# Windowed attention with layer norm, then attention over tree-routed leaf networks

A Trainium2 kernel in raw Bass, and a series of changes to it. Each change is traced through the code, then its result is given.

`window_attention` runs units `u = 2 * b + g`, one group of eight heads of one batch each, and every unit has 64 steps. The tensor engine forms scores into PSUM, and the scalar and vector engines reduce them to row maxima. The work that follows for a unit (window scores, two exponentials, weights, weighted values, totals, division) is issued by `late` one or two units afterwards at fixed step lags. The lists in `JOBS` interleave projections, transposes and the output product, while `sp` moves data and `pool` does residue splits, divisions and constants. Semaphores with running counts order the engines; `leaf_attention` is built in the same manner on the result `x1`.

## The inputs

The reference program's inputs, by name, type and shape:

~~~text
L0_attn_x: float32 [8, 1024, 256]
L0_attn_Wq: float32 [256, 256]
L0_attn_Wk: float32 [256, 256]
L0_attn_Wv: float32 [256, 256]
L0_attn_Wo: float32 [256, 256]
L0_ffn_q_node_w: float32 [15, 256]
L0_ffn_q_node_b: float32 [15]
L0_ffn_q_w1: float32 [16, 256, 64]
L0_ffn_q_b1: float32 [16, 64]
L0_ffn_q_w2: float32 [16, 64, 256]
L0_ffn_q_b2: float32 [16, 256]
L0_ffn_k_node_w: float32 [15, 256]
L0_ffn_k_node_b: float32 [15]
L0_ffn_k_w1: float32 [16, 256, 64]
L0_ffn_k_b1: float32 [16, 64]
L0_ffn_k_w2: float32 [16, 64, 256]
L0_ffn_k_b2: float32 [16, 256]
L0_ffn_v_node_w: float32 [15, 256]
L0_ffn_v_node_b: float32 [15]
L0_ffn_v_w1: float32 [16, 256, 64]
L0_ffn_v_b1: float32 [16, 64]
L0_ffn_v_w2: float32 [16, 64, 256]
L0_ffn_v_b2: float32 [16, 256]
~~~

## The kernel

This version passes the check below. Parts that the changes do not touch are left out, as marked.

~~~python
from contextlib import ExitStack
import concourse.bass as bass
from concourse import mybir
from concourse.alu_op_type import AluOpType as ALU
ACT = mybir.ActivationFunctionType
F32 = mybir.dt.float32
F32R = mybir.dt.float32r
BF16 = mybir.dt.bfloat16
P = 128
LN_EPS = 1e-5
B, S, C = 8, 1024, 256
HEADS, DH = 16, 16
WIN = 64
HALO = WIN // 2
QT = S // P
NBLK = S // WIN
GH = 8
DV = DH + 1
XPAD = HALO + S + (P - HALO)
VT = XPAD // P
KPAD = HALO + S + HALO
STEPS = GH * QT
SPLIT_ROWS = 6 * DH
ROWS = SPLIT_ROWS + 3
JOBS = {
    0: ["m", "V0", "V1", "T0", "T1", "q0", "q1", "k0", "k1", "d0", "V2", "V3", "V4", "S0", "X0", "X1"],
    1: ["m", "X2", "X3", "q0", "T0", "T1", "q1", "k0", "k1", "d0", "O0", "O1", "O2", "O3"],
}
PROJ = "qkd"
WIN_LAG, TOTAL_LAG, PAIR_LAG = 9, 18, 19
EXP_LAGS = 10, 11, 12, 13
WEIGHT_LAGS = 13, 14
PV_LAGS = 15, 16
STACK_INC = 16 * 6
def present(kind, b, g):
    u = 2 * b + g
    return {
        "m": 1 <= u <= 2 * B,
        "T": 2 <= u <= 2 * B + 1,
        "q": 0 <= u + 1 < 2 * B, "k": 0 <= u + 1 < 2 * B, "d": 0 <= u + 1 < 2 * B,
        "X": b + 1 < B,
        "V": 0 <= b < B, "S": 0 <= b < B,
        "O": 1 <= b <= B,
    }[kind]
def counted(kinds, b, g, j):
# ... lines 46 to 54 left out
def before(kinds, b, g, j):
    if isinstance(b, int):
        return counted(kinds, b, g, j)
    return counted(kinds, 2, g, j) + (b - 2) * (counted(kinds, 3, 0, 0) - counted(kinds, 2, 0, 0))
ALL_JOBS = "mTqkXVSO"
SPLIT_JOBS = "mTqkX"
def wait(eng, sem, value):
    if isinstance(value, int) and value <= 0:
        return
    eng.wait_ge(sem, value)
def alone(eng):
    eng.nop(nofuse=True)
def wait_alone(eng, sem, value):
    if not isinstance(value, int) or value > 0:
        eng.wait_ge(sem, value)
        alone(eng)
def window_attention(nc, x, w_q, w_k, w_v, w_o, x1):
    with ExitStack() as ctx:
        def sb(name, shape, dt=F32):
            return ctx.enter_context(nc.sbuf_tensor(name, shape, dt))
        def psum(name, shape):
            return ctx.enter_context(nc.psum_tensor(name, shape, F32))
        def sem(name):
            return ctx.enter_context(nc.semaphore(name))
# ... lines 79 to 160 left out
        def x_tiles(t, b):
            return t[bass.ds(b, 1), :, :].rearrange("o (t p) c -> p (o t) c", p=P)
        def batches(eng, unit):
            unit(-1, 0)
            unit(-1, 1)
            unit(0, 0)
            unit(0, 1)
            unit(1, 0)
            unit(1, 1)
            with eng.Fori(2, B - 1) as b:
                unit(b, 0)
                unit(b, 1)
            unit(B - 1, 0)
            unit(B - 1, 1)
            unit(B, 0)
            unit(B, 1)
        def has(b, lo, hi):
            return (lo <= b < hi) if isinstance(b, int) else lo <= 2 and hi > 6
        def has_scores(b):
            return not isinstance(b, int) or 0 <= b < B
        def job_at(step, lag):
            s = step - 1 - lag
            return s // 4 if s >= 0 and s % 4 == 0 else None
        def jobs(b, g, step, lag):
            j = job_at(step, lag)
            if j is not None and j < len(JOBS[g]):
                name = JOBS[g][j]
                bb = b if isinstance(b, int) else 2
                if present(name[0], bb, g):
                    yield j, name[0], int(name[1:] or 0)
        def late(b, g, step, lag):
            u = 2 * b + g
            for age in (2, 1):
                if isinstance(b, int) and not 0 <= u - age < 2 * B:
                    continue
                drain = 3 if isinstance(b, int) and u - age == 2 * B - 1 and lag >= PV_LAGS[0] else 0
                for h in range(GH):
                    if QT * h + lag + drain == step + STEPS * (age - 1):
                        yield u - age, (g - age) % 2, h
        @block.sync
        def _(sp):
            for i, w in enumerate((w_q, w_k, w_v, w_o)):
                sp.dma_start(w_raw[:, i], w.rearrange("(a p) n -> p a n", p=P)).then_inc(s_w, 16)
            def unit(b, g):
                u = 2 * b + g
                if g == 1 and has(b, -1, 0):
                    wait_alone(sp, s_const, 17)
                if not isinstance(b, int) or 1 <= u <= 2 * B:
                    wait_alone(sp, s_mparts, u)
                    for part in range(3):
                        row = SPLIT_ROWS + part
                        sp.dma_start(q_stack[1 - g][row:row + 1, :, :],
                                     m_parts[:, part, :]).then_inc(s_mrow, 16)
                if g == 0 and has(b, -1, 0):
                    sp.dma_start(x_in[:], x_tiles(x, 0)).then_inc(s_x, 16)
                if g == 0 and has(b, 2, B + 1):
                    store(b - 2)
                    wait_alone(sp, s_store, 16 * (b - 1))
                if g == 0 and has(b, 0, B - 1):
                    wait_alone(sp, s_jmm, before(ALL_JOBS, b, 0, 0))
                    sp.dma_start(x_in[:], x_tiles(x, b + 1)).then_inc(s_x, 16)
                if g == 1 and has(b, 0, B):
                    values(b, 1)
                if g == 1 and isinstance(b, int) and b == B:
                    residual(b)
                for h in range(GH):
                    if g == 1 and h == 0 and has(b, 1, B):
                        residual(b)
                    if g == 0 and h == 6 and has(b, 0, B):
                        values(b, 0)
                    if not isinstance(b, int) or 0 <= u + 1 < 2 * B:
                        load_stack(b, g, h)
            def residual(b):
                wait_alone(sp, s_jmm, before(ALL_JOBS, b, 1, JOBS[1].index("X3") + 1))
                sp.dma_start(y[:], x_tiles(x, b - 1)).then_inc(s_xres, 16)
            def values(b, g):
                wait_alone(sp, s_jdone, before(ALL_JOBS, b, 0, JOBS[0].index("V4")) + 1)
                wait_alone(sp, s_pv, GH * (2 * b + g - 1))
                hs = slice(GH * g, GH * g + GH)
                sp.dma_start(v_win[g][:, 0::2], v_tiles[:, 0:VT - 1, hs]).then_inc(s_vwin[g], 16)
                sp.dma_start(v_win[g][0:64, 1::2], v_tiles[64:P, 0:VT - 1, hs]).then_inc(s_vwin[g], 16)
                sp.dma_start(v_win[g][64:P, 1::2], v_tiles[0:64, 1:VT, hs]).then_inc(s_vwin[g], 16)
            def load_stack(b, g, h):
                u = 2 * b + g
                n = 1 - g
                if h == 0:
                    wait_alone(sp, s_parts, 5 * (u + 2))
                    wait_alone(sp, s_twice, 5 * (u + 2))
                wait_alone(sp, s_win, GH * (u - 1) + h + 1)
                wait_alone(sp, s_diff, STEPS * u + QT * (h + 1))
                rows = slice(DH * h, DH * h + DH)
                half = SPLIT_ROWS // 2
                for parts, stack, cols in ((q_parts, q_stack[n], slice(0, S)),
# ... lines 254 to 259 left out
                    for i, src in enumerate(sources):
                        sp.dma_start(stack[half * i:half * i + half, h, cols], src).then_inc(s_stack[h], 16)
            def store(b):
                wait_alone(sp, s_norm, QT * (b + 1))
                sp.dma_start(x_tiles(x1, b), y[:]).then_inc(s_store, 16)
# ... lines 265 to 268 left out
        def _(pool):
            n = 0
            def const(ins):
                nonlocal n
                n += 1
                ins.then_inc(s_const, 1)
            const(nc.gpsimd.memset(ident[:], 0.0))
            const(nc.gpsimd.memset(window[:], 1.0))
            pool.wait_ge(s_const, 2)
            const(nc.gpsimd.affine_select(out=ident[:], in_=ident[:], compare_op=ALU.not_equal, fill=1.0,
                                          base=0, pattern=[[-1, P]], channel_multiplier=1))
            const(nc.gpsimd.affine_select(out=window[:], in_=window[:], compare_op=ALU.is_ge, fill=0.0,
                                          base=0, pattern=[[-1, WIN]], channel_multiplier=1))
            pool.wait_ge(s_const, 4)
            const(nc.gpsimd.affine_select(out=window[:], in_=window[:], compare_op=ALU.is_ge, fill=0.0,
                                          base=WIN - 1, pattern=[[1, WIN]], channel_multiplier=-1))
            const(nc.gpsimd.memset(ones[:], 1.0))
            const(nc.gpsimd.memset(neg_half[:], -0.5))
            for g in (0, 1):
                const(nc.gpsimd.memset(k_stack[g][0:ROWS, :, 0:HALO], 0.0))
                const(nc.gpsimd.memset(k_stack[g][0:ROWS, :, HALO + S:KPAD], 0.0))
            pool.wait_ge(s_const, 11)
            for g in (0, 1):
                const(nc.gpsimd.memset(k_stack[g][SPLIT_ROWS:ROWS, :, HALO:HALO + S], 1.0))
            pool.wait_ge(s_const, 13)
            const(nc.gpsimd.memset(v_tiles[:, :, :, DH:DV], 1.0))
            pool.wait_ge(s_const, 14)
            const(nc.gpsimd.memset(v_tiles[0:HALO, 0, :, DH:DV], 0.0))
            pool.wait_ge(s_const, 15)
            const(nc.gpsimd.memset(v_tiles[HALO:64, VT - 1, :, DH:DV], 0.0))
            assert n == 16
            pool.wait_ge(s_const, 16)
            nc.gpsimd.memset(v_tiles[64:P, VT - 1, :, DH:DV], 0.0).then_inc(s_const, 1)
            pool.wait_ge(s_const, 17)
            def unit(b, g):
                u = 2 * b + g
                if g == 0 and has(b, 2, B + 1):
                    spread(b - 2)
                for s in range(STEPS):
                    for j, kind, i in jobs(b, g, s, 3):
                        if kind == "m":
                            pool.wait_ge(s_jdone, before(ALL_JOBS, b, g, j) + 1)
                            wait(pool, s_mrow, 48 * (u - 1))
                            alone(pool)
                            nc.gpsimd.tensor_copy(m_parts[:, 1, :], m_rest[:]).then_inc(s_mmid, 1)
                            pool.wait_ge(s_mmid, u)
                            nc.gpsimd.tensor_tensor(m_parts[:, 2, :], m_rest[:], m_parts[:, 1, :],
                                                    ALU.subtract).then_inc(s_mparts, 1)
                        if kind in PROJ:
                            k = before(PROJ, b, g, j)
                            parts = {"q": q_parts, "k": k_parts, "d": d_parts}[kind]
                            low = 3 if kind == "q" else 1
                            cols = slice(512 * i, 512 * i + 512)
                            pool.wait_ge(s_mid, k + 1)
                            nc.gpsimd.tensor_tensor(parts[:, low, cols], rest[:], parts[:, 2, cols],
                                                    ALU.subtract).then_inc(s_parts, 1)
                    for w, o, h in late(b, g, s, PAIR_LAG):
                        if h % 2:
                            pair(b, g, w, h // 2)
                    if s == QT * (GH - 1) + PAIR_LAG - STEPS and g == 1 and has(b, 0, B):
                        pool.wait_ge(s_jdone, before(ALL_JOBS, b, 1, 0))
                        wait(pool, s_tot, 2 * GH * b)
                        alone(pool)
                        nc.gpsimd.tensor_copy(v_sum[1][:], v_sum[0][:, GH:HEADS, :]).then_inc(s_vsum1, 1)
            def pair(b, g, w, p):
                k = 4 * w + p
                pool.wait_ge(s_inv, k + 1)
                if p == 0:
                    wait(pool, s_jdone, before(ALL_JOBS, b, g, JOBS[g].index("T1") + 1))
                t = total[:, p % 2].rearrange("p (a q) d -> p a q d", a=2)
                r = inv[:, p % 2].rearrange("p (a q) -> p a q", a=2).unsqueeze(3).to_broadcast([P, 2, QT, DH])
                dst = att[:, :, 32 * p:32 * p + 32].rearrange("p q (a d) -> p a q d", a=2)
                for a in (0, 1):
                    ins = nc.gpsimd.tensor_tensor(dst[:, a], t[:, a, :, 0:DH], r[:, a], ALU.mult)
                ins.then_inc(s_att, 1)
            def spread(b):
                pool.wait_ge(s_mv, QT * (b + 1))
                alone(pool)
                nc.gpsimd.tensor_scalar(var_eps[:], mean_var[:, :, 1], LN_EPS, None, ALU.add).then_inc(s_veps, 1)
                pool.wait_ge(s_veps, b + 1)
                nc.gpsimd.tensor_tensor(rstd[:], var_eps[:], neg_half[:], ALU.pow).then_inc(s_rstd, 1)
            batches(pool, unit)
            spread(B - 1)
        @block.tensor
        def _(pe):
            pe.wait_ge(s_const, 3)
            def three(out, l_hi, l_lo, r_hi, r_lo, first, last):
                for n, (l, r) in enumerate(((l_hi, r_hi), (l_lo, r_hi), (l_hi, r_lo))):
                    ins = nc.tensor.matmul(out, l, r, start=first and n == 0, stop=last and n == 2)
                return ins
            def job(b, g, j, kind, i, part):
                u = 2 * b + g
                if part == 0:
                    wait(pe, s_jdone, before(ALL_JOBS, b, g, j))
                    if JOBS[g][j - 1] == "d0":
                        wait(pe, s_kdiff, before("d", b, g, j))
                    if kind == "m":
                        pe.wait_ge(s_max, STEPS * u)
                        alone(pe)
                    if kind == "T":
                        pe.wait_ge(s_att, 4 * (u - 1))
                    if kind == "X":
                        pe.wait_ge(s_x, 16 * (b + 2))
# ... lines 372 to 394 left out
                    for t in range(VT):
                        ins = nc.tensor.matmul(p_job[:, 0:C].rearrange("p (h d) -> p h d", d=DH),
                                               ones[:].to_broadcast([P, P]),
                                               v_tiles[:, t, :, 0:DH], start=t == 0, stop=t == VT - 1)
                if kind == "O":
                    q = 2 * i + part
                    for c in (0, 1):
                        cols = slice(P * q, P * q + P)
                        ins = three(p_job[:, C * (q % 2):C * (q % 2) + C], at_hi[:, c, cols],
                                    at_lo[:, c, cols], w_hi[:, 3, c, :], w_lo[:, 3, c, :], c == 0, c == 1)
                if part == 1:
                    ins.then_inc(s_jmm, 1)
            def unit(b, g):
                cur = has_scores(b)
                u = 2 * b + g
                if g == 1 and has(b, -1, 0):
                    pe.wait_ge(s_wlo, 4)
                    pe.wait_ge(s_whi, 4)
                for s in range(STEPS):
                    if cur:
                        if s == 0:
                            scores(u, g, 0, s_diff)
                        if s + 1 < STEPS:
                            scores(u, g, s + 1, s_diff)
                        scores(u, g, s, s_half)
                    for part in (0, 1):
                        for j, kind, i in jobs(b, g, s, part):
                            if kind != "d":
                                job(b, g, j, kind, i, part)
                    for w, o, hh in late(b, g, s, WIN_LAG):
                        window_scores(w, o, hh)
                    for part in (0, 1):
                        for w, o, hh in late(b, g, s, PV_LAGS[part]):
                            weighted_values(w, o, hh, part)
            def scores(u, g, s, which):
# ... lines 430 to 432 left out
                if which is s_diff:
                    if q == 0:
                        pe.wait_ge(s_stack[h], STACK_INC * (u + 1))
                    wait(pe, s_above, k - 1)
                    nc.tensor.matmul(p_diff[s % 2][:], qs, d_stack[0:SPLIT_ROWS, h, :],
                                     start=True, stop=True).then_inc(s_diff, 1)
                else:
                    wait(pe, s_max, k - 1)
                    nc.tensor.matmul(p_half[s % 2][:], qs,
                                     k_stack[g][0:SPLIT_ROWS, h, HALO + S // 2:HALO + S],
                                     start=True, stop=True).then_inc(s_half, 1)
            def window_scores(w, o, h):
                k = GH * w + h
                if h == 0:
                    pe.wait_ge(s_mrow, 48 * (w + 1))
                wait(pe, s_ww, 2 * k)
                for i in range(NBLK):
                    cols = slice(WIN * i, WIN * i + WIN)
                    ins = nc.tensor.matmul(p_win[:, cols], k_stack[o][0:ROWS, h, WIN * i:WIN * i + P],
                                           q_stack[o][0:ROWS, h, cols], start=True, stop=True)
                ins.then_inc(s_win, 1)
            def weighted_values(w, o, h, part):
                k = GH * w + h
                pe.wait_ge(s_ww, 2 * k + part + 1)
                if h == 0:
                    pe.wait_ge(s_vwin[o], 24 * (w - o) + 48)
                if part == 0:
                    wait(pe, s_tot, k)
                for t in range(QT // 2 * part, QT // 2 * part + QT // 2):
                    ins = nc.tensor.matmul(p_pv[:, 2 * DV * t:2 * DV * t + 2 * DV].rearrange("p (n d) -> p n d", n=2),
                                           w_win[:, h % 2, P * t:P * t + P],
                                           v_win[o][:, 2 * t:2 * t + 2, h, :], start=True, stop=True)
                if part == 1:
                    ins.then_inc(s_pv, 1)
            batches(pe, unit)
        @block.scalar
        def _(act):
            act.wait_ge(s_w, 64)
            for w in range(4):
                nc.scalar.activation(w_hi[:, w], w_raw[:, w], ACT.Copy).then_inc(s_whi, 1)
            def job(b, g, j, kind, i):
                u = 2 * b + g
                if kind == "d":
                    act.wait_ge(s_kdiff, before("d", b, g, j) + 1)
                    nc.scalar.activation(d_parts[:, 0, :], k_diff, ACT.Copy).then_inc(s_dhi, 1)
                    return
                act.wait_ge(s_jmm, before(ALL_JOBS, b, g, j) + 1)
                if kind == "m":
                    wait(act, s_mrow, 48 * (u - 1))
                    nc.scalar.activation(m_parts[:, 0, :], p_job[0:64, 0:P], ACT.Copy,
                                         scale=-1.0).then_inc(s_jact, 1)
# ... lines 484 to 488 left out
                if kind in PROJ:
                    if kind == "q" and i == 0:
                        for h in range(GH):
                            wait(act, s_stack[h], STACK_INC * (u + 1))
                    parts = {"q": q_parts, "k": k_parts}[kind]
                    nc.scalar.activation(parts[:, int(kind == "q"), 512 * i:512 * i + 512], p_job[:],
# ... lines 495 to 497 left out
                if kind == "V":
                    if i == 0:
                        for o in (0, 1):
                            wait(act, s_vwin[o], 48 * b)
                    n = min(2, VT - 2 * i)
                    nc.scalar.activation(
# ... lines 504 to 506 left out
            def unit(b, g):
                cur = has_scores(b)
                u = 2 * b + g
                for s in range(STEPS):
                    if cur:
                        k = STEPS * u + s
                        act.wait_ge(s_diff, k + 1)
                        wait(act, s_max, k - 3)
                        nc.scalar.activation(above[:, s % 4], p_diff[s % 2][:], ACT.Relu).then_inc(s_above, 1)
                    for j, kind, i in jobs(b, g, s, 2):
                        if kind in SPLIT_JOBS + "Vd":
                            job(b, g, j, kind, i)
                    for j, kind, i in jobs(b, g, s, 4):
                        if kind in PROJ:
                            if kind == "d":
                                act.wait_ge(s_drest, before("d", b, g, j) + 1)
                            else:
                                act.wait_ge(s_jdone, before(ALL_JOBS, b, g, j) + 1)
                            parts = {"q": q_parts, "k": k_parts, "d": d_parts}[kind]
                            nc.scalar.activation(parts[:, 2, 512 * i:512 * i + 512], rest[:],
                                                 ACT.Copy).then_inc(s_mid, 1)
                    for n in range(4):
                        for w, o, h in late(b, g, s, EXP_LAGS[n]):
                            exponential(GH * w + h, n // 2, n % 2)
            def exponential(k, again, bank):
                cols = slice(512 * bank, 512 * bank + 512)
                if again:
                    act.wait_ge(s_e1, 2 * k + bank + 1)
                    nc.scalar.activation(p_win[:, cols], p_win[:, cols], ACT.Exp).then_inc(s_e2, 1)
                else:
                    act.wait_ge(s_win, k + 1)
                    nc.scalar.activation(p_win[:, cols], p_win[:, cols], ACT.Exp, scale=DH ** -0.5).then_inc(s_e1, 1)
            batches(act, unit)
        @block.vector
        def _(dve):
# ... lines 542 to 546 left out
            for w in range(4):
                dve.wait_ge(s_whi, w + 1)
                nc.vector.tensor_tensor(w_lo[:, w], w_raw[:, w], w_hi[:, w].bitcast(F32),
                                        ALU.subtract).then_inc(s_wlo, 1)
            def job(b, g, j, kind, i):
                u = 2 * b + g
# ... lines 553 to 560 left out
                if kind == "m":
                    wait(dve, s_mparts, u - 1)
                    nc.vector.scalar_tensor_tensor(m_rest[:], p_job[0:64, 0:P], -1.0, m_parts[:, 0, :],
                                                   ALU.mult, ALU.subtract).then_inc(s_jdone, 1)
# ... lines 565 to 573 left out
                if kind in "qk":
                    if kind == "k" and i == 0:
                        dve.wait_ge(s_kfirst, before("d", b, g, j) + 1)
                    wait(dve, s_parts, before(PROJ, b, g, j))
                    parts = {"q": q_parts, "k": k_parts}[kind]
                    nc.vector.tensor_tensor(rest[:], p_job[:], parts[:, int(kind == "q"), 512 * i:512 * i + 512],
# ... lines 580 to 582 left out
                if kind == "S":
                    wait(dve, s_vsum1, b)
                    nc.vector.tensor_copy(v_sum[0][:, :, 0:DH],
                                          p_job[:, 0:C].rearrange("p (h d) -> p h d", d=DH)).then_inc(s_jdone, 1)
                if kind == "O":
                    if i == 0:
                        dve.wait_ge(s_xres, 16 * b)
                    nc.vector.tensor_tensor(y[:, 2 * i:2 * i + 2].rearrange("p t c -> p (t c)"), p_job[:],
                                            y[:, 2 * i:2 * i + 2].rearrange("p t c -> p (t c)"),
                                            ALU.add).then_inc(s_jdone, 1)
                    for q in range(2 * i, 2 * i + 2):
                        dve.wait_ge(s_jdone, before(ALL_JOBS, b, g, j) + 1)
# ... lines 595 to 599 left out
            def normalise(b, q):
                dve.wait_ge(s_rstd, b + 1)
                nc.vector.tensor_scalar(y[:, q], y[:, q], mean_var[:, q, 0:1], rstd[:, q:q + 1],
                                        ALU.subtract, ALU.mult).then_inc(s_norm, 1)
            def unit(b, g):
                cur = has_scores(b)
                u = 2 * b + g
                for s in range(STEPS):
                    h, q = s // QT, s % QT
                    if cur:
                        k = STEPS * u + s
                        dve.wait_ge(s_above, k + 1)
                        dve.wait_ge(s_half, k + 1)
                        alone(dve)
                        nc.vector.tensor_tensor_reduce(
                            out=above[:, s % 4], in0=p_half[s % 2][:], in1=above[:, s % 4], scale=1.0, scalar=-3.0e38,
                            op0=ALU.add, op1=ALU.max, accum_out=row_max[g][:, s:s + 1]).then_inc(s_max, 1)
                    if g == 0 and has(b, 2, B + 1) and 1 <= s <= QT:
                        normalise(b - 2, s - 1)
                    for j, kind, i in jobs(b, g, s, 2):
                        if kind != "V":
                            job(b, g, j, kind, i)
                    for j, kind, i in jobs(b, g, s, 4):
                        if kind in PROJ:
                            dve.wait_ge(s_mid, before(PROJ, b, g, j) + 1)
                            parts = {"q": q_parts, "k": k_parts, "d": d_parts}[kind]
                            copy, of = (0, 1) if kind == "q" else (3, 2)
                            cols = slice(512 * i, 512 * i + 512)
                            nc.vector.tensor_copy(parts[:, copy, cols], parts[:, of, cols]).then_inc(s_twice, 1)
                    for n in (0, 1):
                        for w, o, hh in late(b, g, s, WEIGHT_LAGS[n]):
                            weights(GH * w + hh, hh, n)
                    for w, o, hh in late(b, g, s, TOTAL_LAG):
                        totals(b, w, o, hh)
                    for w, o, hh in late(b, g, s, PAIR_LAG):
                        if hh % 2:
                            k = GH * w + hh
                            dve.wait_ge(s_tot, k + 1)
                            nc.vector.reciprocal(inv[:, hh // 2 % 2],
                                                 total[:, hh // 2 % 2, :, DH]).then_inc(s_inv, 1)
            def weights(k, h, bank):
                cols = slice(512 * bank, 512 * bank + 512)
                dve.wait_ge(s_e2, 2 * k + bank + 1)
                wait(dve, s_pv, k - 1)
                nc.vector.scalar_tensor_tensor(
                    w_win[:, h % 2, cols].rearrange("p (i j) -> p i j", j=WIN),
                    p_win[:, cols].rearrange("p (i j) -> p i j", j=WIN), 1.0,
                    window[:].unsqueeze(1).to_broadcast([P, NBLK // 2, WIN]),
                    ALU.subtract, ALU.mult).then_inc(s_ww, 1)
            def totals(b, w, o, h):
                k = GH * w + h
                dve.wait_ge(s_pv, k + 1)
                if h % 2 == 0:
                    wait(dve, s_att, 4 * w + h // 2 - 1)
                if h == 0 and o == 0:
                    dve.wait_ge(s_jdone, before(ALL_JOBS, b, 1, 0))
                if h == 0 and o == 1:
                    dve.wait_ge(s_vsum1, b)
                bank = p_pv[:, 0:2 * QT * DV].rearrange("p (q n d) -> p q n d", n=2, d=DV)
                for n in (0, 1):
                    rows = slice(64 * n, 64 * n + 64)
                    ins = nc.vector.tensor_tensor(total[rows, h // 2 % 2, QT * (h % 2):QT * (h % 2) + QT, :],
                                                  bank[rows, :, n, :],
                                                  v_sum[o][rows, h, :].unsqueeze(1).to_broadcast([64, QT, DV]),
                                                  ALU.add)
                ins.then_inc(s_tot, 1)
            batches(dve, unit)
            for q in range(QT):
                normalise(B - 1, q)
NETS = 3
LEAVES, LEAF_W = 16, 64
HID = LEAVES * LEAF_W
MT = HID // P
NODES = LEAVES - 1
NODE_PAD = 16
SEL = 2 * LEAVES
FAR = 1.0e30
HALF = S // 2
ITEMS = [(n, t) for n in range(NETS) for t in (0, 1)]
R_JOBS = ["x0", "x1", "x2", "x3", "n0", "s0", "s1"]
R_AT = {2: 0, 3: 1, 4: 2, 5: 3, 6: 4, 8: 5, 9: 6}
A_STEPS = QT + 2
SET_STEPS = 7 + 2 * NETS
BIAS_STEPS = 2 + 13
def leaf_attention(nc, x1, nets, out):
    with ExitStack() as ctx:
        def sb(name, shape, dt=F32):
            return ctx.enter_context(nc.sbuf_tensor(name, shape, dt))
        def psum(name, shape):
            return ctx.enter_context(nc.psum_tensor(name, shape, F32))
        def sem(name):
            return ctx.enter_context(nc.semaphore(name))
# ... lines 692 to 697 left out
        def at(name, offset, shape, dt=F32):
            return nc.alloc_sbuf_tensor_at(name, shape, dt, offset=arena + offset)
# ... lines 700 to 787 left out
        NR = len(R_JOBS)
        NI = len(ITEMS)
        TREE = 9
        def tiles(t, b, first, count):
            rows = t[bass.ds(b, 1), P * first:P * first + P * count, :]
            return rows.rearrange("o (t p) c -> p (o t) c", p=P)
        def batches(eng, batch):
            batch(0, True)
            with eng.Fori(1, B - 1) as b:
                batch(b, True)
            batch(B - 1, False)
        @block.sync
        def _(sp):
            def load_x(b, r):
                sp.dma_start(x_tile[:, r % 2], tiles(x1, b, 2 * r, 2)).then_inc(s_xl[r % 2], 16)
            sp.wait_ge(s_set, 3)
            for n, (node_w, nb, w1, b1, w2, b2) in enumerate(nets):
                sp.dma_start(node_raw[NODE_PAD * n:NODE_PAD * n + NODES, :], node_w).then_inc(s_small, 16)
                sp.dma_start(node_b[:, n, 0:NODES], nb.partition_broadcast(P)).then_inc(s_small, 16)
                for part in (0, 1):
                    rows = slice(SEL * n + LEAVES * part, SEL * n + LEAVES * part + LEAVES)
                    sp.dma_start(b1_raw[rows, :], b1).then_inc(s_small, 16)
                    sp.dma_start(b2_raw[rows, :], b2).then_inc(s_small, 16)
            load_x(0, 0)
            load_x(0, 1)
            def piece(k):
                n, part = k // 4, k % 4
                w1, w2 = nets[n][2], nets[n][4]
                wait(sp, s_wlo, k - 1)
                if part < 2:
                    src = w1[:, P * part:P * part + P, :].rearrange("l p h -> p l h")
                else:
                    rows = w2.rearrange("l h c -> (l h) c").rearrange("(m p) c -> p m c", p=P)
                    src = rows[:, 4 * (part - 2):4 * (part - 2) + 4, :]
                sp.dma_start(stage[:, k % 2].rearrange("p (a c) -> p a c", a=src.shape[1]), src)\
                  .then_inc(s_wl[k % 2], 16)
            piece(0)
            piece(1)
            for r in (2, 3):
                sp.wait_ge(s_rmm, 1 + r - 1)
                load_x(0, r)
            for k in range(2, 4 * NETS):
                piece(k)
            def batch(b, more):
                for k in range(QT):
                    wait_alone(sp, s_store[k % 4], 16 * (QT // 4 * b + k // 4))
                    sp.dma_start(y[:, k % 4:k % 4 + 1], tiles(x1, b, k, 1)).then_inc(s_res[k % 4], 16)
                    if k == 3:
                        wait_alone(sp, s_l2, NI * (b + 1))
                    if more and k == 3:
                        for r in range(4):
                            if r >= 2:
                                wait_alone(sp, s_rmm, 1 + NR * (b + 1) + r - 1)
                            load_x(b + 1, r)
            batches(sp, batch)
        @block.gpsimd
        def _(pool):
            nc.gpsimd.memset(ident[:], 0.0).then_inc(s_set, 1)
            nc.gpsimd.memset(node_raw[:], 0.0).then_inc(s_set, 1)
            nc.gpsimd.memset(node_b[:], 0.0).then_inc(s_set, 1)
            nc.gpsimd.memset(is_hi[:], 0.0).then_inc(s_set, 1)
            nc.gpsimd.memset(is_lo[:], 0.0).then_inc(s_set, 1)
            nc.gpsimd.memset(neg_half[:], -0.5).then_inc(s_set, 1)
            done = 6
            pool.wait_ge(s_set, done)
            nc.gpsimd.affine_select(out=ident[:], in_=ident[:], compare_op=ALU.not_equal, fill=1.0,
                                    base=0, pattern=[[-1, P]], channel_multiplier=1).then_inc(s_set, 1)
            for n in range(NETS):
                for part, t in ((0, is_hi), (1, is_lo)):
                    done += 1
                    pool.wait_ge(s_set, done)
                    nc.gpsimd.affine_select(out=t[:], in_=t[:], compare_op=ALU.not_equal, fill=1.0,
                                            base=-(SEL * n + LEAVES * part), pattern=[[-1, LEAVES]],
                                            channel_multiplier=1).then_inc(s_set, 1)
            def spread(b, k):
                pool.wait_ge(s_mv, QT * b + k + 1)
                alone(pool)
                nc.gpsimd.tensor_scalar(var_eps[:, k % 2:k % 2 + 1], mean_var[:, k % 2, 1:2], LN_EPS, None,
                                        ALU.add).then_inc(s_veps, 1)
                pool.wait_ge(s_veps, QT * b + k + 1)
                nc.gpsimd.tensor_tensor(rstd[:, k % 2:k % 2 + 1], var_eps[:, k % 2:k % 2 + 1], neg_half[:],
                                        ALU.pow).then_inc(s_rstd, 1)
            def store(b, k):
                wait_alone(pool, s_norm, QT * b + k + 1)
                pool.dma_start(tiles(out, b, k, 1), y[:, k % 4:k % 4 + 1]).then_inc(s_store[k % 4], 16)
            def batch(b, more):
                for k in range(QT):
                    spread(b, k)
                    if k >= 1:
                        store(b, k - 1)
                store(b, QT - 1)
            batches(pool, batch)
            for i in range(4):
                pool.wait_ge(s_store[i], 16 * B * QT // 4)
        @block.tensor
        def _(pe):
            def three(out_, l_hi, l_lo, r_hi, r_lo, first, last, skip=False):
                for n, (l, r) in enumerate(((l_hi, r_hi), (l_lo, r_hi), (l_hi, r_lo))):
                    ins = nc.tensor.matmul(out_, l, r, start=first and n == 0, stop=last and n == 2,
                                           skip_group_check=skip)
                return ins
# ... lines 889 to 914 left out
            def first_layer(b, i, m):
                n, t = ITEMS[i]
                if i == 0 and m < 2:
                    wait(pe, s_plo, 2 * QT * b)
                else:
                    pe.wait_ge(s_hlo, MT * (NI * b + i) + m - 1)
# ... lines 921 to 929 left out
            def second_layer(b, i, m):
# ... lines 931 to 933 left out
                if m == 0:
                    if i >= 2:
                        pe.wait_ge(s_olo, NI * b + i - 1)
                    else:
                        wait(pe, s_ex, QT * b)
                pe.wait_ge(s_hlo, MT * (NI * b + i) + m + 1)
                alone(pe)
# ... lines 941 to 984 left out
            def weighted_values(b, k):
                pe.wait_ge(s_plo, 2 * (QT * b + k + 1))
                wait(pe, s_y, QT * b + k)
                for t in range(QT):
                    ins = three(p_out[:, 0:C], pt_hi[:, k % 2, t, :], pt_lo[:, k % 2, t, :],
                                val_hi[:, t, :], val_lo[:, t, :], t == 0, t == QT - 1)
                ins.then_inc(s_av, 1)
# ... lines 992 to 1000 left out
            def batch(b, more):
# ... lines 1002 to 1004 left out
                if start:
                    pe.wait_ge(s_wlo, 2)
                for m in range(MT):
                    first_layer(b, 0, m)
                for i in range(NI):
                    if start:
                        pe.wait_ge(s_wlo, 4 * ITEMS[i][0] + 4)
                    if start and i + 1 < NI:
                        pe.wait_ge(s_wlo, 4 * ITEMS[i + 1][0] + 2)
                    for m in range(MT):
                        second_layer(b, i, m)
# ... lines 1016 to 1028 left out
        def _(act):
# ... lines 1030 to 1046 left out
            def piece(k):
                n, part = k // 4, k % 4
                act.wait_ge(s_wl[k % 2], 16 * (k // 2 + 1))
                if part < 2:
                    dst = w1_hi[:, n, part, :]
                else:
                    dst = w2_hi[:, n, 4 * (part - 2):4 * (part - 2) + 4, :].rearrange("p m c -> p (m c)")
                nc.scalar.activation(dst, stage[:, k % 2], ACT.Copy).then_inc(s_whi, 1)
            def hidden(b, i, m):
                act.wait_ge(s_h1, MT * (NI * b + i) + m + 1)
                nc.scalar.activation(hid_hi[:, m, :], p_one[m % 2][:], ACT.Relu).then_inc(s_hhi, 1)
# ... lines 1058 to 1065 left out
            def batch(b, more):
# ... lines 1067 to 1085 left out
                for k in range(A_STEPS):
# ... lines 1087 to 1094 left out
                    if k < QT:
                        act.wait_ge(s_ntop, QT * b + k + 1)
                        wait(act, s_inv, QT * b + k - 1)
                        nc.scalar.activation(probs[:, k % 2], p_pair[k % 2][:], ACT.Exp,
                                             bias=neg_top[:, k % 2:k % 2 + 1], scale=C ** -0.5,
# ... lines 1100 to 1102 left out
        def _(dve):
            dve.wait_ge(s_bias, 2)
            dve.wait_ge(s_set, SET_STEPS)
            done = 2
            def step(ins):
                nonlocal done
                done += 1
                ins.then_inc(s_bias, 1)
                dve.wait_ge(s_bias, done)
# ... lines 1112 to 1149 left out
            def tree(b):
# ... lines 1151 to 1161 left out
                nc.vector.tensor_scalar(level1[:, :, 0:1], go[:, :, 0:1], -1.0, 1.0,
                                        ALU.mult, ALU.add).then_inc(s_tree, 1)
                n = n + 2
                dve.wait_ge(s_tree, n)
# ... lines 1166 to 1169 left out
            def piece(k):
                n, part = k // 4, k % 4
                dve.wait_ge(s_whi, k + 1)
                if part < 2:
                    hi, lo = w1_hi[:, n, part, :], w1_lo[:, n, part, :]
                else:
                    ms = slice(4 * (part - 2), 4 * (part - 2) + 4)
                    hi, lo = (w[:, n, ms, :].rearrange("p m c -> p (m c)") for w in (w2_hi, w2_lo))
                nc.vector.tensor_tensor(lo, stage[:, k % 2], hi.bitcast(F32), ALU.subtract).then_inc(s_wlo, 1)
            def hidden(b, i, m):
                dve.wait_ge(s_hhi, MT * (NI * b + i) + m + 1)
                nc.vector.scalar_tensor_tensor(hid_lo[:, m, :], p_one[m % 2][:], 0.0,
                                               hid_hi[:, m, :].bitcast(F32), ALU.max,
                                               ALU.subtract).then_inc(s_hlo, 1)
# ... lines 1184 to 1191 left out
            def normalise(b, k):
                dve.wait_ge(s_rstd, QT * b + k + 1)
                nc.vector.tensor_scalar(y[:, k % 4], y[:, k % 4], mean_var[:, k % 2, 0:1], rstd[:, k % 2:k % 2 + 1],
                                        ALU.subtract, ALU.mult).then_inc(s_norm, 1)
# ... lines 1196 to 1256 left out
def kernel(**inputs):
# ... lines 1258 to 1262 left out
    for name in _IN1 + _IN2:
        a = np.ascontiguousarray(inputs[name])
        arrays[f"in_{name}"] = a
        aps[name] = nc.dram_tensor(f"in_{name}", a.shape, mybir.dt.from_np(a.dtype), kind="ExternalInput").ap()
    x1 = nc.dram_tensor("x1", (B, S, C), F32).ap()
    out = nc.dram_tensor("out_0", (B, S, C), F32, kind="ExternalOutput").ap()
# ... lines 1269 to 1272 left out
~~~

## The check

Each version is built for the chip and then run in the instruction-level simulator with its race detector on. The run must end, and the outputs must be finite and agree with the reference within bounds. A version can fail by a data race (a PSUM bank conflict among them), a semaphore race, a deadlock, NaN or inf, wrong values, a read of memory that it has not written, or a refusal by the build. The simulator fills memory that was never written with NaN and refuses most reads of bytes that still belong to an earlier tile.

## Change 1, to the kernel above

~~~diff
--- before.py
+++ after.py
@@ -193,18 +193,16 @@
             for age in (2, 1):
                 if isinstance(b, int) and not 0 <= u - age < 2 * B:
                     continue
-                drain = 3 if isinstance(b, int) and u - age == 2 * B - 1 and lag >= PV_LAGS[0] else 0
                 for h in range(GH):
-                    if QT * h + lag + drain == step + STEPS * (age - 1):
+                    if QT * h + lag == step + STEPS * (age - 1):
                         yield u - age, (g - age) % 2, h
         @block.sync
         def _(sp):
             for i, w in enumerate((w_q, w_k, w_v, w_o)):
                 sp.dma_start(w_raw[:, i], w.rearrange("(a p) n -> p a n", p=P)).then_inc(s_w, 16)
+            wait_alone(sp, s_const, 17)
             def unit(b, g):
                 u = 2 * b + g
-                if g == 1 and has(b, -1, 0):
-                    wait_alone(sp, s_const, 17)
                 if not isinstance(b, int) or 1 <= u <= 2 * B:
                     wait_alone(sp, s_mparts, u)
                     for part in range(3):
@@ -299,7 +297,6 @@
             assert n == 16
             pool.wait_ge(s_const, 16)
             nc.gpsimd.memset(v_tiles[64:P, VT - 1, :, DH:DV], 0.0).then_inc(s_const, 1)
-            pool.wait_ge(s_const, 17)
             def unit(b, g):
                 u = 2 * b + g
                 if g == 0 and has(b, 2, B + 1):
@@ -351,7 +348,9 @@
             spread(B - 1)
         @block.tensor
         def _(pe):
-            pe.wait_ge(s_const, 3)
+            pe.wait_ge(s_const, 17)
+            pe.wait_ge(s_wlo, 4)
+            pe.wait_ge(s_whi, 4)
             def three(out, l_hi, l_lo, r_hi, r_lo, first, last):
                 for n, (l, r) in enumerate(((l_hi, r_hi), (l_lo, r_hi), (l_hi, r_lo))):
                     ins = nc.tensor.matmul(out, l, r, start=first and n == 0, stop=last and n == 2)
@@ -407,9 +406,6 @@
             def unit(b, g):
                 cur = has_scores(b)
                 u = 2 * b + g
-                if g == 1 and has(b, -1, 0):
-                    pe.wait_ge(s_wlo, 4)
-                    pe.wait_ge(s_whi, 4)
                 for s in range(STEPS):
                     if cur:
                         if s == 0:
~~~

The change removes the `drain` delay from `late`, moves `sp`'s wait on `s_const` and the tensor engine's weight waits ahead of their first unit, and drops `pool`'s last wait on `s_const`. Two things are to be checked: whether every reader of `v_tiles` still runs after its last memset, and whether the last unit's work in `late` still meets every wait on `s_pv`, `s_tot` and `s_att`.

The last memset of `v_tiles` is the one that brings `s_const` to 17. `sp` now waits for 17 before any unit, so its copies in `values` follow it, and `pe.wait_ge(s_const, 17)` precedes every matmul. `pool` itself no longer waits, and the Trainium skill (GPSIMD Engine Reference) states that consecutive Pool instructions are no barrier between Q7 cores. Its next instruction is the subtract of `q0` in unit (-1, 1), behind `pool.wait_ge(s_mid, k + 1)`. The scalar engine raises `s_mid` only after passing its wait on `s_jmm` for that job, and those matmuls stand behind 17. The memset has ended.

Only unit 15 had `drain`. Without it, head h has matmuls at steps 8h+15 and 8h+16, its total at 8h+18 and an odd head's pair at 8h+19. The total awaits `s_pv` from 8h+16, and the next head's matmuls at 8h+23 await that total. The last pair falls at step 11 of unit 17, and `T0` there awaits `s_att` 64, which is 16 units of four pairs, at step 17. Each of these waits points to an earlier step.

Verdict: it passes the check.

Result: the version passed the check.

## Change 2, to the kernel above

~~~diff
--- before.py
+++ after.py
@@ -327,7 +327,7 @@
                             pair(b, g, w, h // 2)
                     if s == QT * (GH - 1) + PAIR_LAG - STEPS and g == 1 and has(b, 0, B):
                         pool.wait_ge(s_jdone, before(ALL_JOBS, b, 1, 0))
-                        wait(pool, s_tot, 2 * GH * b)
+                        wait(pool, s_tot, 8 * b)
                         alone(pool)
                         nc.gpsimd.tensor_copy(v_sum[1][:], v_sum[0][:, GH:HEADS, :]).then_inc(s_vsum1, 1)
             def pair(b, g, w, p):
~~~

The change lowers the count of `s_tot` for which `pool` waits before it copies into `v_sum[1]`, from `2 * GH * b` to `8 * b`. Two things are to be checked: whether every read of `v_sum[1]` by `totals` for the previous batch ends before the copy, and whether `pool`'s waits on `s_inv` in `pair` cover those reads in every unit that copies.

`totals` adds one to `s_tot` per head, sixteen per batch. For batch b-1 the reads of `v_sum[1]` belong to unit 2b-1, heads 16b-8 to 16b-1, and the last of them brings `s_tot` to 16b. The count `8 * b` is reached before that, so this line alone does not order the copy.

The copy stands in unit 2b+1 at step 56 + 19 - 64 = 11. At that step `late` yields w = 2b-1 and h = 7, since 8·7 + 19 = 11 + 64. `pair` therefore runs ahead of the copy in `pool`'s code, with `pool.wait_ge(s_inv, k + 1)` at k = 4(2b-1) + 3, a count of 8b. The reciprocal that supplies it follows `dve.wait_ge(s_tot, k + 1)` with k = 16b-1, a count of 16b, so every read has ended.

With a loop variable `b`, `late` skips no age, and for b = 1 and b = 7 the unit u-2 is 1 and 13, inside the range. For b = 0 that unit is -1 and no earlier batch has read `v_sum[1]`. A lower count adds no blocking.

Verdict: it passes the check.

Result: the version passed the check.

## Change 3, on top of change 1

~~~diff
--- before.py
+++ after.py
@@ -200,9 +200,10 @@
         def _(sp):
             for i, w in enumerate((w_q, w_k, w_v, w_o)):
                 sp.dma_start(w_raw[:, i], w.rearrange("(a p) n -> p a n", p=P)).then_inc(s_w, 16)
-            wait_alone(sp, s_const, 17)
             def unit(b, g):
                 u = 2 * b + g
+                if g == 1 and has(b, -1, 0):
+                    wait_alone(sp, s_const, 17)
                 if not isinstance(b, int) or 1 <= u <= 2 * B:
                     wait_alone(sp, s_mparts, u)
                     for part in range(3):
@@ -452,12 +453,13 @@
                 pe.wait_ge(s_ww, 2 * k + part + 1)
                 if h == 0:
                     pe.wait_ge(s_vwin[o], 24 * (w - o) + 48)
-                if part == 0:
-                    wait(pe, s_tot, k)
-                for t in range(QT // 2 * part, QT // 2 * part + QT // 2):
-                    ins = nc.tensor.matmul(p_pv[:, 2 * DV * t:2 * DV * t + 2 * DV].rearrange("p (n d) -> p n d", n=2),
-                                           w_win[:, h % 2, P * t:P * t + P],
-                                           v_win[o][:, 2 * t:2 * t + 2, h, :], start=True, stop=True)
+                if h % 2 == 0 and part == 0:
+                    wait(pe, s_tot, 4 * w + h // 2)
+                for i in range(NBLK // 2 * part, NBLK // 2 * part + NBLK // 2):
+                    at = 136 * (h % 2) + DV * (i // 2)
+                    half = slice(64 * (i % 2), 64 * (i % 2) + 64)
+                    ins = nc.tensor.matmul(p_pv[half, at:at + DV], w_win[:, h % 2, WIN * i:WIN * i + WIN],
+                                           v_win[o][:, i, h, :], start=True, stop=True)
                 if part == 1:
                     ins.then_inc(s_pv, 1)
             batches(pe, unit)
~~~

The change makes `weighted_values` issue one matmul per block into half the partitions of `p_pv`, with a new column layout and a wait on `s_tot` for even heads only, and moves `sp`'s wait on `s_const` into a unit. Two things are to be checked: whether `totals` reads `p_pv` where `weighted_values` writes it, and whether the `s_tot` wait protects `p_pv` until `totals` has read it.

`weighted_values` for head 0 of unit 0 writes at `at = 136 * (h % 2) + DV * (i // 2)`, so columns 0 to 135 in both halves. `totals` still views the bank as `"p (q n d) -> p q n d"` with two blocks of 17, so for n = 0 it reads columns 34q to 34q+16 of rows 0 to 63. At q = 4 these are columns 136 to 152, which only an odd head writes. `dve.wait_ge(s_pv, k + 1)` asks for 1, which head 0 alone supplies.

Head 1 cannot have filled them. Its matmuls need `s_ww` 3, from `weights` at vector step 21, while the total of head 0 stands at step 18. The Trainium skill (PSUM — Partial Sum Buffer) states that VectorE's queue is strict FIFO. The total therefore reads columns of `p_pv` that nothing has written.

`s_tot` still counts heads, yet head 2 asks for 1 where two totals precede it, and head 1 asks for none. Block 1 also lands at column 0 where `totals` expects column 17. Both faults lie behind that first read of `p_pv`.

Verdict: it reads memory that it has not written, or goes out of bounds.

Result: the version read memory that it had not written, or went out of bounds.

~~~text
RuntimeError: Attempt to read data for psum tensor p_pv (id: 6) accessed memory that's partially uninitialized
~~~

## Change 4, on top of change 1

~~~diff
--- before.py
+++ after.py
@@ -24,10 +24,10 @@
 ROWS = SPLIT_ROWS + 3
 JOBS = {
     0: ["m", "V0", "V1", "T0", "T1", "q0", "q1", "k0", "k1", "d0", "V2", "V3", "V4", "S0", "X0", "X1"],
-    1: ["m", "X2", "X3", "q0", "T0", "T1", "q1", "k0", "k1", "d0", "O0", "O1", "O2", "O3"],
+    1: ["m", "X2", "X3", "T0", "T1", "q0", "q1", "k0", "k1", "d0", "O0", "O1", "O2", "O3"],
 }
 PROJ = "qkd"
-WIN_LAG, TOTAL_LAG, PAIR_LAG = 9, 18, 19
+WIN_LAG, PAIR_LAG = 9, 19
 EXP_LAGS = 10, 11, 12, 13
 WEIGHT_LAGS = 13, 14
 PV_LAGS = 15, 16
@@ -324,7 +324,7 @@
                             pair(b, g, w, h // 2)
                     if s == QT * (GH - 1) + PAIR_LAG - STEPS and g == 1 and has(b, 0, B):
                         pool.wait_ge(s_jdone, before(ALL_JOBS, b, 1, 0))
-                        wait(pool, s_tot, 2 * GH * b)
+                        wait(pool, s_tot, 8 * b)
                         alone(pool)
                         nc.gpsimd.tensor_copy(v_sum[1][:], v_sum[0][:, GH:HEADS, :]).then_inc(s_vsum1, 1)
             def pair(b, g, w, p):
@@ -406,6 +406,9 @@
             def unit(b, g):
                 cur = has_scores(b)
                 u = 2 * b + g
+                if g == 1 and has(b, -1, 0):
+                    pe.wait_ge(s_wlo, 4)
+                    pe.wait_ge(s_whi, 4)
                 for s in range(STEPS):
                     if cur:
                         if s == 0:
@@ -452,12 +455,13 @@
                 pe.wait_ge(s_ww, 2 * k + part + 1)
                 if h == 0:
                     pe.wait_ge(s_vwin[o], 24 * (w - o) + 48)
-                if part == 0:
-                    wait(pe, s_tot, k)
-                for t in range(QT // 2 * part, QT // 2 * part + QT // 2):
-                    ins = nc.tensor.matmul(p_pv[:, 2 * DV * t:2 * DV * t + 2 * DV].rearrange("p (n d) -> p n d", n=2),
-                                           w_win[:, h % 2, P * t:P * t + P],
-                                           v_win[o][:, 2 * t:2 * t + 2, h, :], start=True, stop=True)
+                if h % 2 == 0 and part == 0:
+                    wait(pe, s_tot, 4 * w + h // 2)
+                for i in range(NBLK // 2 * part, NBLK // 2 * part + NBLK // 2):
+                    at = 136 * (h % 2) + DV * (i // 2)
+                    half = slice(64 * (i % 2), 64 * (i % 2) + 64)
+                    ins = nc.tensor.matmul(p_pv[half, at:at + DV], w_win[:, h % 2, WIN * i:WIN * i + WIN],
+                                           v_win[o][:, i, h, :], start=True, stop=True)
                 if part == 1:
                     ins.then_inc(s_pv, 1)
             batches(pe, unit)
@@ -625,14 +629,9 @@
                     for n in (0, 1):
                         for w, o, hh in late(b, g, s, WEIGHT_LAGS[n]):
                             weights(GH * w + hh, hh, n)
-                    for w, o, hh in late(b, g, s, TOTAL_LAG):
-                        totals(b, w, o, hh)
                     for w, o, hh in late(b, g, s, PAIR_LAG):
                         if hh % 2:
-                            k = GH * w + hh
-                            dve.wait_ge(s_tot, k + 1)
-                            nc.vector.reciprocal(inv[:, hh // 2 % 2],
-                                                 total[:, hh // 2 % 2, :, DH]).then_inc(s_inv, 1)
+                            pair(b, w, o, hh // 2)
             def weights(k, h, bank):
                 cols = slice(512 * bank, 512 * bank + 512)
                 dve.wait_ge(s_e2, 2 * k + bank + 1)
@@ -642,23 +641,20 @@
                     p_win[:, cols].rearrange("p (i j) -> p i j", j=WIN), 1.0,
                     window[:].unsqueeze(1).to_broadcast([P, NBLK // 2, WIN]),
                     ALU.subtract, ALU.mult).then_inc(s_ww, 1)
-            def totals(b, w, o, h):
-                k = GH * w + h
-                dve.wait_ge(s_pv, k + 1)
-                if h % 2 == 0:
-                    wait(dve, s_att, 4 * w + h // 2 - 1)
-                if h == 0 and o == 0:
+            def pair(b, w, o, p):
+                k = 4 * w + p
+                dve.wait_ge(s_pv, GH * w + 2 * p + 2)
+                wait(dve, s_att, k - 1)
+                if p == 0 and o == 0:
                     dve.wait_ge(s_jdone, before(ALL_JOBS, b, 1, 0))
-                if h == 0 and o == 1:
+                if p == 0 and o == 1:
                     dve.wait_ge(s_vsum1, b)
-                bank = p_pv[:, 0:2 * QT * DV].rearrange("p (q n d) -> p q n d", n=2, d=DV)
-                for n in (0, 1):
-                    rows = slice(64 * n, 64 * n + 64)
-                    ins = nc.vector.tensor_tensor(total[rows, h // 2 % 2, QT * (h % 2):QT * (h % 2) + QT, :],
-                                                  bank[rows, :, n, :],
-                                                  v_sum[o][rows, h, :].unsqueeze(1).to_broadcast([64, QT, DV]),
-                                                  ALU.add)
-                ins.then_inc(s_tot, 1)
+                sums = v_sum[o][:, 2 * p:2 * p + 2, :].unsqueeze(2).to_broadcast([P, 2, QT, DV])
+                nc.vector.tensor_tensor(total[:, p % 2].rearrange("p (a q) d -> p a q d", a=2),
+                                        p_pv[:, 0:2 * QT * DV].rearrange("p (a q d) -> p a q d", a=2, d=DV),
+                                        sums, ALU.add).then_inc(s_tot, 1)
+                dve.wait_ge(s_tot, k + 1)
+                nc.vector.reciprocal(inv[:, p % 2], total[:, p % 2, :, DH]).then_inc(s_inv, 1)
             batches(dve, unit)
             for q in range(QT):
                 normalise(B - 1, q)
~~~

The change computes totals and reciprocals per pair of heads in a vector-engine `pair`, gives `p_pv` a matching per-block layout, adjusts the `s_tot` counts, and moves `T0` and `T1` before `q0` in `JOBS[1]`. Two things are to be checked: whether every wait on `s_tot` counts pairs and protects `p_pv` and `v_sum`, and whether the earlier `T0` can always have its `s_att` count without a circular wait.

The vector engine's `pair` raises `s_tot` once per pair, four per unit. Before an even head's matmuls, `wait(pe, s_tot, 4 * w + h // 2)` asks for every earlier pair, so `p_pv` has been read, and the odd head follows on the same queue. `pair` awaits `s_pv` at `GH * w + 2 * p + 2`, both heads. The Trainium skill (TensorE: Matmul & The Clock Gate) states that matmuls complete in program order, so the increment on each head's last matmul covers the rest. Its view `"p (a q d) -> p a q d"` reads column 136a + 17q, which is `at` for a = h % 2 and q = i // 2. `pool`'s `8 * b` is four pairs for each of units 0 to 2b-1, through the last reader of `v_sum[1]`.

`T0` has index 3, hence tensor step 13 of unit u, and awaits `s_att` 4(u-1), the pairs through unit u-2. The last of those falls at step 11 of unit u. It needs head 7's matmuls at steps 7 and 8, which need `weights` at steps 5 and 6. Head 6 needs pair 2, at step 59 of unit u-1. Every supplier precedes step 13, so no circle forms.

Verdict: it passes the check.

Result: the version passed the check.

## Change 5, on top of change 4

~~~diff
--- before.py
+++ after.py
@@ -193,16 +193,18 @@
             for age in (2, 1):
                 if isinstance(b, int) and not 0 <= u - age < 2 * B:
                     continue
+                drain = 3 if isinstance(b, int) and u - age == 2 * B - 1 and lag >= PV_LAGS[0] else 0
                 for h in range(GH):
-                    if QT * h + lag == step + STEPS * (age - 1):
+                    if QT * h + lag + drain == step + STEPS * (age - 1):
                         yield u - age, (g - age) % 2, h
         @block.sync
         def _(sp):
             for i, w in enumerate((w_q, w_k, w_v, w_o)):
                 sp.dma_start(w_raw[:, i], w.rearrange("(a p) n -> p a n", p=P)).then_inc(s_w, 16)
-            wait_alone(sp, s_const, 17)
             def unit(b, g):
                 u = 2 * b + g
+                if g == 1 and has(b, -1, 0):
+                    wait_alone(sp, s_const, 17)
                 if not isinstance(b, int) or 1 <= u <= 2 * B:
                     wait_alone(sp, s_mparts, u)
                     for part in range(3):
@@ -297,6 +299,7 @@
             assert n == 16
             pool.wait_ge(s_const, 16)
             nc.gpsimd.memset(v_tiles[64:P, VT - 1, :, DH:DV], 0.0).then_inc(s_const, 1)
+            pool.wait_ge(s_const, 17)
             def unit(b, g):
                 u = 2 * b + g
                 if g == 0 and has(b, 2, B + 1):
@@ -324,7 +327,7 @@
                             pair(b, g, w, h // 2)
                     if s == QT * (GH - 1) + PAIR_LAG - STEPS and g == 1 and has(b, 0, B):
                         pool.wait_ge(s_jdone, before(ALL_JOBS, b, 1, 0))
-                        wait(pool, s_tot, 8 * b)
+                        wait(pool, s_tot, 2 * GH * b)
                         alone(pool)
                         nc.gpsimd.tensor_copy(v_sum[1][:], v_sum[0][:, GH:HEADS, :]).then_inc(s_vsum1, 1)
             def pair(b, g, w, p):
@@ -455,13 +458,12 @@
                 pe.wait_ge(s_ww, 2 * k + part + 1)
                 if h == 0:
                     pe.wait_ge(s_vwin[o], 24 * (w - o) + 48)
-                if h % 2 == 0 and part == 0:
-                    wait(pe, s_tot, 4 * w + h // 2)
-                for i in range(NBLK // 2 * part, NBLK // 2 * part + NBLK // 2):
-                    at = 136 * (h % 2) + DV * (i // 2)
-                    half = slice(64 * (i % 2), 64 * (i % 2) + 64)
-                    ins = nc.tensor.matmul(p_pv[half, at:at + DV], w_win[:, h % 2, WIN * i:WIN * i + WIN],
-                                           v_win[o][:, i, h, :], start=True, stop=True)
+                if part == 0:
+                    wait(pe, s_tot, k)
+                for t in range(QT // 2 * part, QT // 2 * part + QT // 2):
+                    ins = nc.tensor.matmul(p_pv[:, 2 * DV * t:2 * DV * t + 2 * DV].rearrange("p (n d) -> p n d", n=2),
+                                           w_win[:, h % 2, P * t:P * t + P],
+                                           v_win[o][:, 2 * t:2 * t + 2, h, :], start=True, stop=True)
                 if part == 1:
                     ins.then_inc(s_pv, 1)
             batches(pe, unit)
~~~

The change restores the `drain` delay, the `s_const` waits in `sp` and `pool`, the two-block matmuls of `weighted_values`, and the `s_tot` counts `k` and `2 * GH * b`. Two things are to be checked: whether the vector engine's `pair` raises `s_tot` to the counts that `weighted_values` and `pool` await, and whether it reads `p_pv` in the layout that `weighted_values` writes.

In the version it starts from, the vector engine's `pair` adds one to `s_tot` per two heads, after `dve.wait_ge(s_pv, GH * w + 2 * p + 2)`. For pair 0 of unit 0 that count is 2. `s_pv` rises once per head, at the end of part 1. `weighted_values` now runs `wait(pe, s_tot, k)` in part 0 of every head, so head 1 of unit 0 asks for 1, at step 23 of unit 1.

The circle closes there. Head 0 brings `s_pv` to 1, and the tensor engine stops at head 1 until `s_tot` is 1. Pair 0 supplies that only after `s_pv` is 2, and the second increment stands behind the stopped wait. The vector engine does not even reach `pair` at step 27, since step 24 awaits `s_half` from a matmul queued behind head 1. The machine stands still.

Two further faults lie beyond this stop. `pool`'s `2 * GH * b` asks for 16 in unit 3, when units 0 and 1 give eight pairs. Both heads of a pair also write columns 34t to 34t+33, where `pair` reads 136a + 17q, but that read is never issued.

Verdict: it deadlocks.

Result: the version deadlocked.

~~~text
DeadlockException: Deadlock detected!
simulate(): machine quiescent with 41 timeline(s) still parked — deadlock:
  core 0 I-10034: parked on SemWait { wait: SyncWait { sync_type: semaphore, id: 128, ant_name: Some("half_scores"), wait_mode: sem_ge_imm, wait_value: Some(89), wait_reg: None }, receive_overhead_ns: 11 }
  core 0 I-1918: parked on DeviceAcquire { device: Engine { engine: PE, component: WAIT_STAGE }, role: OTHER, parts: DeviceParts { mask: 65535, mode: 0 } }
  core 0 I-1918: parked on SemWait { wait: SyncWait { sync_type: semaphore, id: 136, ant_name: Some("totals"), wait_mode: sem_ge_imm, wait_value: Some(1), wait_reg: None }, receive_overhead_ns: 29 }
  core 0 I-1919: parked on DeviceAcquire { device: Engine { engine: PE, component: WAIT_STAGE }, role: OTHER, parts: DeviceParts { mask: 65535, mode: 0 } }
[cut]
~~~
